# A change to a kernel

A Trainium2 kernel in raw Bass. Each change is traced through the code before it is run; then its result is given, and at the end why.

## The inputs

From the reference program:

~~~python
kernel_name = 'mk_audio_tower_d4_tok_audfeat512_r4_869778'
~~~

The reference program's inputs, by name, type and shape:

~~~text
x: float32 [4, 750, 128]
L0_tok_W: float32 [128, 640]
L0_tok_b: float32 [128]
L0_tok_gamma: float32 [128]
L0_tok_beta: float32 [128]
L0_attn_W_qkv: float32 [128, 256]
L0_attn_gn_qkv_scale: float32 [256]
L0_attn_gn_qkv_bias: float32 [256]
L0_attn_rel_emb: float32 [32, 511]
L0_attn_gn_out_scale: float32 [128]
L0_attn_gn_out_bias: float32 [128]
L0_ffn_rc_w1: float32 [128, 128, 3]
L0_ffn_rc_b1: float32 [128]
L0_ffn_rc_w2: float32 [10, 128, 3]
L0_ffn_rc_b2: float32 [10]
L0_ffn_sh_w1: float32 [512, 128, 9]
L0_ffn_sh_b1: float32 [512]
L0_ffn_sh_w2: float32 [128, 512, 1]
L0_ffn_sh_b2: float32 [128]
L0_ffn_e_w1: float32 [10, 128, 512]
L0_ffn_e_b1: float32 [10, 512]
L0_ffn_e_w2: float32 [10, 512, 128]
L0_ffn_e_b2: float32 [10, 128]
L0_ffn_ln_g: float32 [128]
L0_ffn_ln_b: float32 [128]
L1_attn_Wq: float32 [128, 128]
L1_attn_bq: float32 [128]
L1_attn_Wk: float32 [128, 128]
L1_attn_bk: float32 [128]
L1_ffn_attn_w: float32 [128, 1]
L1_ffn_attn_b: float32 [1]
L1_ffn_gate_w: float32 [128, 8]
L1_ffn_gate_b: float32 [8]
L1_ffn_w1: float32 [8, 128, 512]
L1_ffn_b1: float32 [8, 512]
L1_ffn_w2: float32 [8, 512, 128]
L1_ffn_b2: float32 [8, 128]
L2_attn_W1: float32 [128, 10]
L2_attn_W2: float32 [10, 128]
L2_ffn_router_w: float32 [128, 8]
L2_ffn_router_b: float32 [8]
L2_ffn_Wi: float32 [8, 128, 512]
L2_ffn_Wh: float32 [8, 128, 512]
L2_ffn_b: float32 [8, 512]
L2_ffn_Wo: float32 [8, 128, 128]
L2_ffn_bo: float32 [8, 128]
L3_attn_Wl: float32 [16, 128, 128]
L3_attn_bl: float32 [16, 128]
L3_attn_Wq: float32 [16, 128, 32]
L3_attn_Wk: float32 [16, 128, 32]
L3_attn_Wv: float32 [16, 128, 32]
L3_attn_Wo: float32 [128, 512]
L3_attn_bo: float32 [128]
L3_ffn_Wg: float32 [128, 8]
L3_ffn_W1: float32 [8, 128, 512]
L3_ffn_b1: float32 [8, 512]
L3_ffn_W2: float32 [8, 512, 128]
L3_ffn_b2: float32 [8, 128]
L3_ffn_ln_g: float32 [128]
L3_ffn_ln_b: float32 [128]
L3_ffn_out_g: float32 [128]
L3_ffn_out_b: float32 [128]
~~~

## The kernel

This version passes the check below. Parts that the changes do not touch are left out, as marked.

~~~python
from contextlib import ExitStack
import numpy as np
import concourse.bass as bass
from concourse import mybir
ALU = mybir.AluOpType
ACT = mybir.ActivationFunctionType
AX = mybir.AxisListType
F32 = mybir.dt.float32
BF16 = mybir.dt.bfloat16
U32 = mybir.dt.uint32
F32R = mybir.dt.float32r
P = 128
B = 4
S_IN = 750
CONTEXT = 5
L = S_IN - CONTEXT + 1
HALF = L // 2
# ... lines 18 to 21 left out
TILES = -(-L // P)
LP = TILES * P
LEAD = 8
ZW = LEAD + B * LP
BANK = 512
class Chain:
    def __init__(self, eng, sem, turn=0, per_turn=0):
        self.eng, self.sem, self.base, self.per_turn, self.n = eng, sem, turn * per_turn, per_turn, 0
    def link(self, ins):
        self.n += 1
        ins.then_inc(self.sem, 1)
        self.eng.wait_ge(self.sem, self.base + self.n)
    def end(self):
        assert self.n == self.per_turn, (self.n, self.per_turn)
def apart(eng, passed):
    eng.sem_inc(passed, 1)
class Alloc:
# ... lines 39 to 51 left out
    def sb(self, name, shape, dt=F32):
        return self.ctx.enter_context(self.nc.sbuf_tensor(f"{self.stage}_{name}", shape, dt))
    def ps(self, name, shape, dt=F32):
        return self.ctx.enter_context(self.nc.psum_tensor(f"{self.stage}_{name}", shape, dt))
    def sem(self, name):
        self.used.append(self.ctx.enter_context(self.nc.semaphore(f"{self.stage}_{name}")))
        return self.used[-1]
    def sems(self, name, n):
        return [self.sem(f"{name}{i}") for i in range(n)]
def h_chunk(hT, b, half):
    return hT[:, bass.ds(b * L + half * HALF, HALF)]
def z_chunk(zT, b, half, shift=0):
# ... lines 64 to 69 left out
        filled = a.sem("filled")
# ... lines 71 to 89 left out
def token_conv(nc, io, K):
    hT = K["hT"]
    with ExitStack() as ctx:
# ... lines 93 to 95 left out
        cols = a.sb("cols", [P, 3])
        stats = a.sb("stats", [P, 2 * B * 6])
# ... lines 98 to 100 left out
        x_in, w_in = a.sem("x_in"), a.sem("w_in")
        conv_done, acc_used, y_done, var_done, sd_done, chain = (a.sem(n) for n in (
# ... lines 103 to 122 left out
        def _(act):
            act.sem_inc(acc_used, 2)
            act.wait_ge(w_in, 32)
            with act.Fori(0, B) as b:
                for half in range(2):
                    act.wait_ge(conv_done, b * 2 + half + 1)
                    nc.scalar.activation(h_chunk(hT, b, half), acc[half][:, 0:HALF], ACT.Relu,
                                         bias=cols[:, 0:1]).then_inc(acc_used, 1)
            act.wait_ge(var_done, 1)
            nc.scalar.activation(s[:, 0:1], mv[:, 1:2], ACT.Sqrt, bias=K["eps5"][:, 0:1]).then_inc(sd_done, 1)
        @block.vector
        def _(dve):
# ... lines 135 to 140 left out
            nc.vector.bn_aggr(mv[:], stats[:]).then_inc(var_done, 1)
            dve.wait_ge(var_done, 1)
            dve.wait_ge(sd_done, 1)
# ... lines 144 to 149 left out
def layer_norm(nc, K, name, src="hT", affine_d=None, add=False):
    hT, zT = K["hT"], K["zT"]
# ... lines 152 to 157 left out
    with ExitStack() as ctx:
# ... lines 159 to 219 left out
        def _(act):
# ... lines 221 to 223 left out
            def copies(c):
                nc.scalar.copy(dev[c][:], d[c % D][:, 0:HALF]).then_inc(act_copied, 1)
            def roots(g):
                act.wait_ge(var_ready, g + 1)
                nc.scalar.activation(sd[g][:], var[:, 0:SUB], ACT.Sqrt, bias=K["eps5"][:, 0:1]).then_inc(sd_ready, 1)
# ... lines 229 to 235 left out
            if affine_d is not None and not add:
                act.wait_ge(beta_in, 16)
                for c, (b, half) in enumerate(CHUNKS):
                    act.wait_ge(scaled, c + 1)
                    nc.scalar.activation(z_chunk(zT, b, half), xn[c % 2][:], ACT.Identity, bias=beta[:, 0:1]).then_inc(moved, 1)
        @block.vector
        def _(dve):
# ... lines 243 to 245 left out
            def invert(g):
                dve.wait_ge(sd_ready, g + 1)
                nc.vector.reciprocal(rstd[g][:], sd[g][:]).then_inc(rstd_ready, 1)
# ... lines 249 to 278 left out
def audio_tower(nc, io, out, scratch):
    with ExitStack() as ctx:
        a = Alloc(nc, ctx, "tower")
        K = {
            "ident": a.sb("ident", [P, P]),
# ... lines 284 to 288 left out
            "zT": a.sb("zT", [P, ZW]),
            "eps5": a.sb("eps5", [P, 1]),
            "eps4": a.sb("eps4", [P, 1]),
# ... lines 292 to 294 left out
        K["gathered"] = a.sems("gathered", B)
        K["scattered3"] = a.sems("scattered3_", 2)
        K["first_back"] = a.sem("first_back")
        K["second_back"] = a.sems("second_back", B)
        load_constants(nc, io, K)
        for n in range(len(STAGES)):
            if n > 0:
                layer_norm(nc, K, f"ln{n}")
            STAGES[n](nc, io, K, scratch)
# ... lines 304 to 309 left out
STAGES[0] = lambda nc, io, K, scratch: token_conv(nc, io, K)
HEADS0 = 8
HD = P // HEADS0
QD = HD // 2
PAIRS = B * HEADS0
REL_L = 256
REL = 2 * REL_L - 2
FAR = L - 1 - REL
SKEW_TILES = REL // P + 1
SKEW_W = [REL - P * t for t in range(SKEW_TILES)]
SKEW_PAD = [-(-w // P) * P for w in SKEW_W]
SKEW_ROW = BANK + P
QUARTER = (L + 3) // 4
QUARTERS = (0, QUARTER, HALF, HALF + QUARTER - 1)
LEFT_PART = (0, 0, 1, 1, 0, 2)
RIGHT_PART = (0, 1, 0, 1, 2, 0)
NPART = len(LEFT_PART)
def split3(nc, c, parts, src, rest, done):
    c.link(nc.vector.tensor_copy(parts[0], src))
    c.link(nc.vector.tensor_tensor(rest, src, parts[0], ALU.subtract))
    c.link(nc.vector.tensor_copy(parts[1], rest))
    c.link(nc.vector.tensor_tensor(rest, rest, parts[1], ALU.subtract))
    nc.vector.tensor_copy(parts[2], rest).then_inc(done, 1)
HIGH_BITS = 0xFFFFF000
def split2(nc, dve, src, masked, hi, lo, high, n):
    nc.vector.tensor_scalar(masked.bitcast(U32), src.bitcast(U32), HIGH_BITS, None, ALU.bitwise_and).then_inc(high, 1)
    dve.wait_ge(high, n)
    nc.vector.tensor_copy(hi, masked)
    return nc.vector.tensor_tensor(lo, src, masked, ALU.subtract)
# ... lines 339 to 341 left out
        mm = nc.tensor.matmul(out, w[i], x[j], start=(start and n == 0),
                              stop=(stop and n == len(terms) - 1))
    return mm
class GroupNorm:
    def __init__(self, a, name, avg, cols, g_ps, eps):
        self.avg, self.cols, self.g_ps, self.eps = avg, cols, g_ps, eps
        self.passed = a.sem(f"{name}_passed")
        self.stats = a.sb(f"{name}_stats", [P, 12])
        self.work = a.sb(f"{name}_work", [P, 8])
        self.mean_in, self.g_mean, self.spread_in, self.g_var, self.sd_done, self.affine_ready = (
            a.sem(f"{name}_{s}") for s in ("mean_in", "g_mean", "spread_in", "g_var", "sd_done", "affine_ready"))
    LINKS = 6
    def dve(self, nc, dve, c, x, n):
        w, g = self.work, self.g_ps
        c.link(nc.vector.bn_stats(self.stats[:, 0:6], x[:, 0:HALF]))
        c.link(nc.vector.bn_stats(self.stats[:, 6:12], x[:, HALF:L]))
        apart(dve, self.passed)
        nc.vector.bn_aggr(w[:, 0:2], self.stats[:]).then_inc(self.mean_in, 1)
        dve.wait_ge(self.mean_in, n + 1)
        dve.wait_ge(self.g_mean, n + 1)
        c.link(nc.vector.tensor_tensor(w[:, 2:3], w[:, 0:1], g[:, 0:1], ALU.subtract))
        nc.vector.scalar_tensor_tensor(out=w[:, 3:4], in0=w[:, 2:3], scalar=w[:, 2:3], in1=w[:, 1:2],
                                       op0=ALU.mult, op1=ALU.add).then_inc(self.spread_in, 1)
        dve.wait_ge(self.sd_done, n + 1)
        c.link(nc.vector.reciprocal(w[:, 5:6], w[:, 4:5]))
        c.link(nc.vector.tensor_tensor(w[:, 6:7], w[:, 5:6], self.cols[:, 0:1], ALU.mult))
        c.link(nc.vector.tensor_tensor(w[:, 7:8], w[:, 6:7], g[:, 0:1], ALU.mult))
        nc.vector.tensor_tensor(w[:, 7:8], self.cols[:, 1:2], w[:, 7:8], ALU.subtract).then_inc(self.affine_ready, 1)
    def pe(self, nc, pe, n):
        pe.wait_ge(self.mean_in, n + 1)
        nc.tensor.matmul(self.g_ps[:, 0:1], self.avg, self.work[:, 0:1], start=True, stop=True).then_inc(self.g_mean, 1)
        pe.wait_ge(self.spread_in, n + 1)
        nc.tensor.matmul(self.g_ps[:, 1:2], self.avg, self.work[:, 3:4], start=True, stop=True).then_inc(self.g_var, 1)
    def act(self, nc, act, n):
        act.wait_ge(self.g_var, n + 1)
        nc.scalar.activation(self.work[:, 4:5], self.g_ps[:, 1:2], ACT.Sqrt, bias=self.eps).then_inc(self.sd_done, 1)
def rel_projection(nc, io, K, scratch, v_tok, rel96, relv):
    zT = K["zT"]
    lhs_d, rhs_d = scratch["rel_lhs"], scratch["rel_rhs"]
    with ExitStack() as ctx:
        a = Alloc(nc, ctx, "relproj")
        w = a.sb("w", [P, 2, P])
        cols = a.sb("cols", [P, 2, 2])
        gavg = a.sb("gavg", [P, P])
        rel16 = a.sb("rel16", [2 * QD, BANK])
        relc = a.sb("relc", [2 * QD, BANK])
        relp = a.sb("relp", [2 * QD, 3, BANK], BF16)
# ... lines 389 to 407 stand in the diff
            sp.dma_start(w[:], io["rel_w"]).then_inc(w_in, 16)
            sp.dma_start(cols[:], io["rel_gn"]).then_inc(w_in, 16)
            sp.dma_start(gavg[:], io["avg8"]).then_inc(w_in, 16)
            sp.dma_start(relv_col[:], io["relv_col"]).then_inc(w_in, 16)
# ... lines 412 to 501 stand in the diff
        self.first = isinstance(m, int) and self.n == 0
        self.early = isinstance(m, int) and self.n < 2
def rel_attention(nc, io, K, scratch, v_tok, rel96, relv):
    with ExitStack() as ctx:
        a = Alloc(nc, ctx, "rel")
        lhs = [a.sb(f"lhs{i}", [2 * NPART * QD, LP], BF16) for i in range(2)]
        rhs = [a.sb(f"rhs{i}", [NPART * QD, LP], BF16) for i in range(2)]
        r_sb = [a.sb(f"r_sb{i}", [P, SKEW_TILES, BANK]) for i in range(2)]
        bias = [[a.sb(f"bias{i}_{t}", [P, SKEW_W[t]]) for t in range(SKEW_TILES)] for i in range(2)]
        probs = [a.sb(f"probs{i}", [P, TILES, LP]) for i in range(2)]
        shear = [[a.sb(f"shear{i}_{t}", [P, SKEW_PAD[t]]) for t in range(SKEW_TILES)] for i in range(2)]
        probsT = [a.sb(f"probsT{i}", [P, TILES, LP]) for i in range(2)]
        shearT = a.sb("shearT", [P, SKEW_TILES, BANK])
        v_pad = [a.sb(f"v_pad{i}", [P, TILES, 2 * HD]) for i in range(2)]
        relv_pad = [a.sb(f"relv_pad{i}", [P, SKEW_TILES, 2 * HD]) for i in range(2)]
        o_sb = a.sb("o_sb", [P, QUARTER])
        nmax = [a.sb(f"nmax{i}", [P, TILES]) for i in range(2)]
        sums = [a.sb(f"sums{i}", [P, TILES]) for i in range(2)]
        rsum = [a.sb(f"rsum{i}", [P, TILES]) for i in range(2)]
        s_ps = [a.ps(f"s_ps{i}", [P, 2 * BANK]) for i in range(2)]
        t_ps = [a.ps(f"t_ps{i}", [P, BANK]) for i in range(2)]
        x_ps = a.ps("x_ps", [P, BANK])
        o_ps = a.ps("o_ps", [P, BANK])
        in_sem = a.sems("pair_in", 2)
        bias_out = [a.sems(f"bias_out{i}_", SKEW_TILES) for i in range(2)]
        bias_in = [a.sems(f"bias_in{i}_", SKEW_TILES) for i in range(2)]
        probs_out, shear_in = a.sems("probs_out", 2), a.sems("shear_in", 2)
        t_copied = a.sems("t_copied", 2)
        names = ("r_full", "r_copied", "a_full", "a_copied", "s_full", "max_ready", "exp_done", "rs_ready",
                 "scaled", "t_full", "v_ready", "o_full", "o_copied", "o_stored", "filled", "passed", "biased")
        (r_full, r_copied, a_full, a_copied, s_full, max_ready, exp_done, rs_ready,
         scaled, t_full, v_ready, o_full, o_copied, o_stored, filled, passed, biased) = (a.sem(n) for n in names)
        NS, T = SKEW_TILES, TILES
        ADDED = 4
        LAG = 2
        def turning(now, old, t):
            return (old, T - LAG + t) if t < LAG else (now, t - LAG)
        blocks_of = [w // P for w in SKEW_PAD]
        block = ctx.enter_context(nc.Block())
        def turns(eng, body):
            t = [Turn(0, k) for k in range(PAIRS)]
            body(t[0], None, None)
            body(t[1], t[0], None)
            body(t[2], t[1], t[0])
            with eng.Fori(0, (PAIRS - 4) // 2) as m:
                for k in range(2):
                    body(Turn(m, k + 3), Turn(m, k + 2), Turn(m, k + 1))
# ... lines 549 to 551 left out
        def sheared(name, slot, t, step, width):
            rows = scratch[name]
            at = (slot * SKEW_TILES + t) * P * SKEW_ROW
            return bass.AP(rows.tensor, rows.offset + at, [[step, P], [1, width]])
        def copy_turned(eng, copy, pair, t, i):
# ... lines 557 to 560 left out
            copy(probsT[pair.slot][:, j0:j0 + T // 2, t * P:(t + 1) * P],
                 t_ps[i][:, 0:T // 2 * P].rearrange("p (j i) -> p j i", i=P)).then_inc(t_copied[i], 1)
        @block.sync
        def _(sp):
            def store_probs(now, t):
                sp.wait_ge(scaled, now.n * T + t + 1)
                sp.dma_start(scratch["rel_probs"][now.slot, t, :, 0:SKEW_W[t]],
                             probs[now.slot][:, t, L - SKEW_W[t]:L]).then_inc(probs_out[now.slot], 16)
            def load_bias(new, old, t):
                sp.wait_ge(bias_out[new.slot][t], new.turn * 16 + 16)
# ... lines 571 to 573 left out
                sp.dma_start(bias[new.slot][t][:], sheared("rel_bias", new.slot, t, SKEW_ROW - 1, SKEW_W[t])
                             ).then_inc(bias_in[new.slot][t], 16)
            def store_output(turn):
                sp.wait_ge(o_copied, turn + 1)
                for q, c0 in enumerate(QUARTERS):
                    c1 = (QUARTERS + (L,))[q + 1]
                    sp.dma_start(scratch["rel_out"][bass.ds(turn, 1), :, c0:c1].squeeze(0),
                                 o_sb[q * 2 * HD:(q + 1) * 2 * HD, 0:c1 - c0]).then_inc(o_stored, 16)
            def body(new, now, old):
                if old is not None and now is not None and not now.early:
                    sp.wait_ge(shear_in[now.slot], now.turn * (16 * NS))
                    apart(sp, passed)
                for t in range(NS):
                    if new is not None:
                        if old is not None:
                            sp.wait_ge(bias_in[new.slot][t], new.turn * 16)
                            apart(sp, passed)
                        sp.wait_ge(r_copied, new.n * NS + t + 1)
                        sp.dma_start(scratch["rel_bias"][new.slot, t, :, 0:SKEW_W[t]], r_sb[new.slot][:, t, 0:SKEW_W[t]]
# ... lines 593 to 597 left out
                    if t == 2 and old is not None and old.slot == 0 and not old.first:
                        store_output(old.turn - 1)
# ... lines 600 to 603 left out
                if now is not None:
                    sp.wait_ge(probs_out[now.slot], now.turn * (16 * NS) + 16 * NS)
# ... lines 606 to 608 left out
                    for t in range(NS):
                        sp.dma_start(shear[now.slot][t][:], sheared("rel_probs", now.slot, t, SKEW_ROW + 1, SKEW_PAD[t])
                                     ).then_inc(shear_in[now.slot], 16)
                if new is None and now is None:
                    store_output(old.turn)
# ... lines 614 to 616 left out
        def _(pool):
# ... lines 618 to 621 left out
            for i in range(2):
                nc.gpsimd.tensor_copy(relv_pad[i][:, :, i * HD:(i + 1) * HD], relv[:]).then_inc(filled, 1)
            def body(new, now, old):
# ... lines 625 to 629 left out
                nc.gpsimd.tensor_copy(v_pad[now.slot][:, :, now.slot * HD:(now.slot + 1) * HD],
                                      v_tok[:, :, bass.ds(now.n * HD, HD)]).then_inc(v_ready, 1)
            turns(pool, body)
        @block.tensor
        def _(pe):
            def position(new, now, old, t):
# ... lines 636 to 640 left out
                if t == 0:
                    pe.wait_ge(in_sem[new.slot], new.turn * 32 + 32)
                nc.tensor.matmul(x_ps[:, 0:SKEW_W[t]], lhs[new.slot][:, t * P:(t + 1) * P], rel96[:, 0:SKEW_W[t]],
                                 start=True, stop=True).then_inc(r_full, 1)
            def scores(now, t):
# ... lines 646 to 648 left out
                for c0, c1 in ((0, BANK), (BANK, L)):
                    first = L
                    mm = nc.tensor.matmul(s_ps[i][:, c0:c1], lhs[now.slot][0:NPART * QD, t * P:(t + 1) * P],
# ... lines 652 to 654 left out
                        mm = nc.tensor.matmul(s_ps[i][:, first:c1], K["ident"][:], bias[now.slot][t][:, b0:b0 + c1 - first],
                                              start=False, stop=True)
# ... lines 657 to 667 left out
            def turn_shear(new, old, t):
                if t == 0:
                    pe.wait_ge(shear_in[old.slot], old.turn * (16 * NS) + 16 * NS)
# ... lines 671 to 678 left out
            def values(old, tiles):
                if tiles[0] == 0:
# ... lines 681 to 683 left out
                    if old.slot == 0 and not old.first:
                        pe.wait_ge(o_copied, old.turn)
# ... lines 686 to 724 left out
        def _(act):
            def load(pair):
                act.dma_start(lhs[pair.slot][:], scratch["rel_lhs"][bass.ds(pair.n, 1), :, :].squeeze(0)).then_inc(in_sem[pair.slot], 16)
                act.dma_start(rhs[pair.slot][:], scratch["rel_rhs"][bass.ds(pair.n, 1), :, :].squeeze(0)).then_inc(in_sem[pair.slot], 16)
            def copy_position(new, old, t):
                if old is not None:
                    act.wait_ge(bias_out[new.slot][t], new.turn * 16)
                    apart(act, passed)
                act.wait_ge(r_full, new.n * NS + t + 1)
                nc.scalar.copy(r_sb[new.slot][:, t, 0:SKEW_W[t]], x_ps[:, 0:SKEW_W[t]]).then_inc(r_copied, 1)
            def body(new, now, old):
# ... lines 736 to 739 left out
                for t in range(T):
# ... lines 741 to 747 left out
                    if now is not None:
                        act.wait_ge(max_ready, now.n * T + t + 1)
                        if t == 0 and not now.early:
                            act.wait_ge(t_full, now.n * 2 * T - 2 * T)
                            act.wait_ge(probs_out[now.slot], now.turn * (16 * NS))
                            act.wait_ge(rs_ready, now.n * T - T)
                        nc.scalar.activation(probs[now.slot][:, t, 0:L], s_ps[t % 2][:, 0:L], ACT.Exp,
                                             bias=nmax[now.slot][:, t:t + 1],
                                             accum_out=sums[now.slot][:, t:t + 1]).then_inc(exp_done, 1)
                    if old is not None and LAG <= t < NS + LAG:
# ... lines 758 to 762 left out
                        nc.scalar.copy(shearT[:, 0:n, k * P:(k + 1) * P],
                                       x_ps[:, 0:n * P].rearrange("p (j i) -> p j i", j=n)).then_inc(a_copied, 1)
# ... lines 765 to 768 left out
        def _(dve):
            def scale(now, t):
                n = now.n * T + t + 1
                dve.wait_ge(exp_done, n)
                nc.vector.reciprocal(rsum[now.slot][:, t:t + 1], sums[now.slot][:, t:t + 1]).then_inc(rs_ready, 1)
# ... lines 774 to 807 left out
def rel_output(nc, io, K, scratch):
    hT = K["hT"]
    with ExitStack() as ctx:
        a = Alloc(nc, ctx, "relout")
        gavg = a.sb("gavg", [P, P])
        cols = a.sb("cols", [P, 2])
        o = a.sb("o", [P, B, L])
        y = [a.sb(f"y{i}", [P, L]) for i in range(2)]
        g_ps = a.ps("g_ps", [P, BANK])
        gn = GroupNorm(a, "out", gavg[:], cols[:], g_ps, K["eps4"][:, 0:1])
        w_in, scaled, added, chain = (a.sem(n) for n in ("w_in", "scaled", "added", "chain"))
# ... lines 819 to 830 left out
        def _(act):
            for b in range(B):
# ... lines 833 to 836 left out
                nc.scalar.activation(y[b % 2][:], o[:, b, :], ACT.Identity, bias=gn.work[:, 7:8],
                                     scale=gn.work[:, 6:7]).then_inc(scaled, 1)
# ... lines 839 to 848 left out
def stage1(nc, io, K, scratch):
    with ExitStack() as ctx:
        a = Alloc(nc, ctx, "stage1")
        v_tok = a.sb("v_tok", [P, TILES, PAIRS * HD])
        rel96 = a.sb("rel96", [2 * NPART * QD, BANK], BF16)
        relv = a.sb("relv", [P, SKEW_TILES, HD])
        scratch["rel_lhs"] = nc.dram_tensor("rel_lhs", (PAIRS, 2 * NPART * QD, LP), BF16, kind="Internal").ap()
        scratch["rel_rhs"] = nc.dram_tensor("rel_rhs", (PAIRS, NPART * QD, LP), BF16, kind="Internal").ap()
        scratch["rel_bias"] = nc.dram_tensor("rel_bias", (2, SKEW_TILES, P, SKEW_ROW), F32, kind="Internal").ap()
        scratch["rel_probs"] = nc.dram_tensor("rel_probs", (2, SKEW_TILES, P, SKEW_ROW), F32, kind="Internal").ap()
        scratch["rel_out"] = nc.dram_tensor("rel_out", (PAIRS // 2, 2 * HD, L), F32, kind="Internal").ap()
# ... lines 860 to 865 left out
def stage1_layout(f):
    chan = np.arange(2 * P).reshape(HEADS0, 4, QD)
    qk = np.concatenate([chan[:, 0].ravel(), chan[:, 1].ravel()])
    v = chan[:, 2:].ravel()
    gn = np.stack([f["L0_attn_gn_qkv_scale"], f["L0_attn_gn_qkv_bias"]], 1)
    rel = f["L0_attn_rel_emb"]
    col = np.minimum(np.arange(BANK), REL)
    rev = np.where(col < REL, REL - 1 - col, REL)
    relq, relk, relv = rel[:QD], rel[QD:2 * QD], rel[2 * QD:]
# ... lines 875 to 887 left out
HID = 512
HJ = HID // P
def top2_gates(nc, K, a, block, lg, lg_ready, E, gates, pack, pack_ps, packT, gates_d):
# ... lines 891 to 898 left out
    iota_in, found, diff_ready, exp_ready, packed, turned, copied, chain = (a.sem(f"top2_{n}") for n in (
# ... lines 900 to 954 left out
                mm = nc.tensor.transpose(pack_ps[0:W, t * P:(t + 1) * P], gates[:, b * TILES + t, :], K["ident"][:])
            mm.then_inc(turned, 1)
def experts(nc, K, scratch, name, E, kind, weights, b2, gates_d, y, z_parts):
    zT = K["zT"]
    with ExitStack() as ctx:
# ... lines 960 to 972 left out
        w_in = a.sems("w_in", 2)
        rows_in, b_full, y_set, h_full, ex_done, low_done, h_done, o_full, y_done, part_done, high, w_split = (
# ... lines 975 to 1096 left out
ZERO_ROWS = 22
def conv_router(nc, io, K, best, at, xs):
    zT = K["zT"]
    with ExitStack() as ctx:
# ... lines 1101 to 1107 left out
        zeros = a.sb("zeros", [P, ZERO_ROWS * P])
        c_ps = [a.ps(f"c_ps{i}", [P, BANK]) for i in range(2)]
        l_ps = a.ps("l_ps", [P, TILES, E0])
        w_in, filled, zeroed, xs_zero, conv_done, rc_done, l_done, lg_ready, best_ready, found = (a.sem(n) for n in (
# ... lines 1112 to 1114 left out
        def _(sp):
# ... lines 1116 to 1119 left out
            for store, blocks in zip(xs, (NB0, LIST3)):
                per = blocks * SLOT // P
                rows = store.rearrange("(p q) d -> p (q d)", q=per)
                for q in range(0, per, ZERO_ROWS):
                    cols = slice(q * P, min(q + ZERO_ROWS, per) * P)
# ... lines 1125 to 1173 left out
def sorted_experts(nc, io, K, best, at, y, xs, ys):
    zT = K["zT"]
# ... lines 1176 to 1179 left out
    W_BUFS, X_BUFS, Y_BUFS = 4, 4, 3
    PIECE = ZW // B
    with ExitStack() as ctx:
# ... lines 1183 to 1200 left out
        both = a.sb("both", [P, TOK_TILES + 1, E], BF16)
# ... lines 1202 to 1221 left out
        w_in, consts_in, high, z_split, w_split, z_full, z_tok_ready, diff_ready, exp_ready, chain = (
# ... lines 1223 to 1237 left out
        before = sort_c[:, o:o + E * E].rearrange("p (e f) -> p e f", e=E)
# ... lines 1239 to 1305 left out
        def _(pe):
# ... lines 1307 to 1320 left out
            def project(b, i):
                pe.wait_ge(h_done, b * (2 * HJ) + (i * HJ + 2 * HJ))
                pe.wait_ge(y_done, b * 2 + (i + 1))
                for j in range(HJ):
                    mm = nc.tensor.matmul(ob[i][:, 0:HALF], w2[:, j, :], hid[i][:, j, :],
                                          start=(j == 0), stop=(j == HJ - 1))
                mm.then_inc(o_full, 1)
# ... lines 1328 to 1344 left out
            def turn(n):
                pe.wait_ge(x_in[n % X_BUFS], 16 * (n // X_BUFS + 1))
                if n >= 2:
                    pe.wait_ge(xT_ready, n - 1)
                for s in range(2):
                    mm = nc.tensor.transpose(tr[n % 2][:, s * P:(s + 1) * P], x[n % X_BUFS][:, s, :], K["ident"][:])
                mm.then_inc(x_full, 1)
# ... lines 1352 to 1378 left out
                    mm = nc.tensor.transpose(tr[n % 2][:, i * P:(i + 1) * P], zT[:, at_col:at_col + P], K["ident"][:])
# ... lines 1380 to 1407 left out
        def _(act):
# ... lines 1409 to 1433 left out
            for n in range(NB):
                for j in range(HJ):
# ... lines 1436 to 1440 left out
                    nc.scalar.activation(ex[:, j, :], bank[:, j % 2 * SLOT:(j % 2 + 1) * SLOT], ACT.Exp,
                                         bias=w[n % W_BUFS][:, W_B1 + j:W_B1 + j + 1]).then_inc(ex_done, 1)
# ... lines 1443 to 1447 left out
        def _(dve):
# ... lines 1449 to 1454 left out
            def split_rows(b):
# ... lines 1456 to 1458 left out
                cols = slice(b * PIECE, (b + 1) * PIECE)
# ... lines 1460 to 1582 left out
def sort_layout(E):
    NB = block_count(E)
    thresholds = np.broadcast_to(np.arange(SLOTS_MAX) * SLOT, (E, SLOTS_MAX))
    before = np.where(np.arange(E)[None, :] < np.arange(E)[:, None], SLOT, 0)
    starts = np.broadcast_to((np.arange(NB) * SLOT)[:, None], (NB, E))
    iota = np.broadcast_to(np.arange(E), (TOK_TILES, E))
    row = np.concatenate([v.reshape(-1) for v in (thresholds, before, starts, iota)]).astype(np.float32)
# ... lines 1590 to 1615 left out
def plain_router(nc, io, K, name, E, w_name, b_name, gates_d, pack):
    zT = K["zT"]
    with ExitStack() as ctx:
# ... lines 1619 to 1621 left out
        bias = a.sb("bias", [P, E])
# ... lines 1623 to 1627 left out
        w_in, l_done, lg_ready = (a.sem(n) for n in ("w_in", "l_done", "lg_ready"))
# ... lines 1629 to 1654 left out
def listed_experts(nc, io, K, keep, y, xs, ys):
    zT = K["zT"]
# ... lines 1657 to 1659 left out
    BUFS = 4
    LOOPED = (NB - 3) // BUFS
    with ExitStack() as ctx:
# ... lines 1663 to 1695 left out
        wg_in, consts_in, l_full, lg_ready, best_ready, found, diff_ready, exp_ready, chain = (a.sem(n) for n in (
# ... lines 1697 to 1701 left out
        w_in = a.sems("w_in", BUFS)
# ... lines 1703 to 1709 left out
        before = sort_c[:, o:o + E * E].rearrange("p (e f) -> p e f", e=E)
# ... lines 1711 to 1781 left out
        def _(pe):
# ... lines 1783 to 1794 left out
                    mm = nc.tensor.transpose(tr[n % 2][:, i * P:(i + 1) * P], zT[:, at_col:at_col + P], K["ident"][:])
# ... lines 1796 to 1804 left out
            def turn(n, s, slot, loads):
                pe.wait_ge(x_in[slot], loads)
                pe.wait_ge(xT_ready, n + 1)
                for i in range(2):
                    mm = nc.tensor.transpose(tr[s][:, i * P:(i + 1) * P], x[slot][:, i, :], K["ident"][:])
                mm.then_inc(x_full, 1)
# ... lines 1811 to 1863 left out
        def _(act):
# ... lines 1865 to 1870 left out
            for n in range(NB):
                if n >= 2:
                    act.wait_ge(s_full, n - 1)
                for j in range(HJ):
# ... lines 1875 to 1877 left out
                    gelu = nc.scalar.activation(hid[n % 2][:, j, :], bank[:, j % 2 * SLOT:(j % 2 + 1) * SLOT], ACT.Gelu_apprx_tanh,
                                                bias=w[n % BUFS][:, W_B1 + j:W_B1 + j + 1])
# ... lines 1880 to 1973 left out
def stage8(nc, io, K, scratch):
    with ExitStack() as ctx:
        a = Alloc(nc, ctx, "stage8")
        y = a.sb("y", [P, B * L])
        keep = a.sb("keep", [P, B * LP])
# ... lines 1979 to 1984 left out
                nc.vector.tensor_copy(keep[:], K["zT"][:, LEAD:ZW]).then_inc(kept, 1)
# ... lines 1986 to 1991 left out
def sort_layout3():
    thresholds = np.broadcast_to(np.arange(SLOTS_MAX) * SLOT, (E3, SLOTS_MAX))
    before = np.where(np.arange(E3)[None, :] < np.arange(E3)[:, None], SLOT, 0)
    starts = np.broadcast_to((np.arange(NB3) % LIST3 * SLOT)[:, None], (NB3, E3))
    iota = np.broadcast_to(np.arange(E3), (TOK_TILES, E3))
    row = np.concatenate([v.reshape(-1) for v in (thresholds, before, starts, iota)]).astype(np.float32)
# ... lines 1998 to 2009 left out
def dense_attention(nc, io, K, name, w_name, b_name, scale, row_tiles, rows):
    hT, zT = K["hT"], K["zT"]
    with ExitStack() as ctx:
# ... lines 2013 to 2015 left out
        R = row_tiles * P // 2 - P // 2 + rows
        HB = T // 2
        w = a.sb("w", [P, 2, R])
        bias = a.sb("bias", [R, 2])
        z_tok = a.sb("z_tok", [P, B, T, P])
        qk = [a.sb(f"qk{j}", [R, B, LP]) for j in range(2)]
# ... lines 2022 to 2043 left out
        def _(pe):
            def project(b):
                for j in range(2):
                    for half in range(2):
                        k = b * 4 + j * 2 + half
                        if k >= 2:
                            pe.wait_ge(p_copied, k - 1)
                        nc.tensor.matmul(o_ps[half][0:R, 0:HALF], w[:, j, :], z_chunk(zT, b, half),
                                         start=True, stop=True).then_inc(p_full, 1)
                for i in range(2):
                    if b > 0:
                        pe.wait_ge(zt_copied, (b - 1) * 2 + i + 1)
                    for j in range(HB):
                        at = LEAD + b * LP + (i * HB + j) * P
                        mm = nc.tensor.transpose(t_ps[i][:, j * P:(j + 1) * P], zT[:, at:at + P], K["ident"][:])
                    mm.then_inc(zt_full, 1)
# ... lines 2060 to 2073 left out
            def turn(n):
                pe.wait_ge(scaled, n + 1)
                for i in range(2):
                    if n == 0:
                        pe.wait_ge(zt_copied, (B - 1) * 2 + i + 1)
                    else:
                        pe.wait_ge(t_copied, (n - 1) * 2 + i + 1)
                    for j in range(HB):
                        k = i * HB + j
                        mm = nc.tensor.transpose(t_ps[i][:, j * P:(j + 1) * P], probs[n % PROBS][:, k * P:(k + 1) * P],
                                                 K["ident"][:])
                    mm.then_inc(t_full, 1)
# ... lines 2086 to 2108 left out
        def _(act):
            def take(b):
                for j in range(2):
                    for half in range(2):
                        act.wait_ge(p_full, b * 4 + j * 2 + half + 1)
                        nc.scalar.activation(qk[j][:, b, half * HALF:(half + 1) * HALF], o_ps[half][0:R, 0:HALF], ACT.Identity,
                                             bias=bias[:, j:j + 1], scale=(scale, 1.0)[j]).then_inc(p_copied, 1)
# ... lines 2116 to 2140 left out
            def keep(b):
                for i in range(2):
                    dve.wait_ge(zt_full, b * 2 + i + 1)
                    nc.vector.tensor_copy(z_tok[:, b, i * HB:(i + 1) * HB, :],
                                          t_ps[i][:, 0:HB * P].rearrange("p (j i) -> p j i", i=P)).then_inc(zt_copied, 1)
# ... lines 2146 to 2183 left out
    low = np.stack([f["L2_attn_W1"], f["L2_attn_W2"].T], 1)
# ... lines 2185 to 2195 left out
    zT = K["zT"]
# ... lines 2197 to 2203 left out
        row = a.sb("row", [1, L])
# ... lines 2205 to 2215 left out
        g_ps = a.ps("g_ps", [P, BANK])
        w_ps = a.ps("w_ps", [P, BANK])
        w_in, s_full, exp_in, exp_done, row_ready, b_full, pooled_ready, g_full, gexp_in, gexp_done, wts_ready, w_full, chain, chain2, filled = (
            a.sem(n) for n in ("w_in", "s_full", "exp_in", "exp_done", "row_ready", "b_full", "pooled_ready", "g_full",
                               "gexp_in", "gexp_done", "wts_ready", "w_full", "chain", "chain2", "filled"))
# ... lines 2221 to 2283 left out
    hT, zT = K["hT"], K["zT"]
# ... lines 2285 to 2292 left out
        w_in = a.sems("w_in", 2)
# ... lines 2294 to 2378 left out
RING = 5
# ... lines 2380 to 2390 left out
    hT, zT = K["hT"], K["zT"]
# ... lines 2392 to 2396 left out
        bias = a.sb("bias", [P, E2, 4])
# ... lines 2398 to 2410 left out
        g_ps = [a.ps(f"g_ps{i}", [P, BANK]) for i in range(RING)]
        b_ps = a.ps("b_ps", [P, BANK])
        o_ps = [a.ps(f"o_ps{i}", [P, BANK]) for i in range(2)]
        w_in = a.sems("w_in", 2)
# ... lines 2415 to 2683 left out
        w_in, m_full, b_full, m_copied, bv_ready, o_full, shifted, chain = (a.sem(n) for n in (
            "w_in", "m_full", "b_full", "m_copied", "bv_ready", "o_full", "shifted", "chain"))
# ... lines 2686 to 2761 left out
def causal_attention(nc, io, K, merged, wo):
    hT, zT = K["hT"], K["zT"]
    with ExitStack() as ctx:
        a = Alloc(nc, ctx, "caus")
        T = TILES
        K_S, K_T = 3 * D3, 3 * D3 + 2
# ... lines 2768 to 2775 left out
        v_tok = [a.sb(f"v_tok{i}", [P, T, P]) for i in range(2)]
# ... lines 2777 to 3048 left out
            nc.vector.tensor_copy(identb[:], K["ident"][:]).then_inc(filled, 1)
# ... lines 3050 to 3167 left out
    scratch = {}
# ... lines 3169 to 3171 left out
~~~

## The check

Each version is built for the chip and then run in the instruction-level simulator with its race detector on. The run must end, and the outputs must be finite and agree with the reference within bounds. A version can fail by a data race, a semaphore race, a deadlock, NaN or inf, wrong values, a read of memory that it has not written, or a refusal by the build. The simulator fills memory that was never written with NaN and refuses most reads of bytes that still belong to an earlier tile. The race detector takes semaphore waits and drains, with what follows from them, as order. Queue order serves between TensorE's matmuls and transposes, except in the row-tile case below; on another engine it does not order a compute instruction's write after an earlier compute instruction's read, whatever the distance. It also counts as data races, when nothing orders them, two engines on one PSUM bank and 32-partition quadrant, reads included; two matmuls from different row tiles of one tiling mode into one bank and quadrant; and two Pool instructions in which different Q7 cores both read or both write the same 16 partitions, the cores being counted from each operand's start partition. A wait on an engine's compute instruction covers its earlier compute instructions. Most reads of SBUF or PSUM bytes last written under another tensor's name are refused, padding included.

## Change 1, to the kernel above

~~~diff
--- before.py
+++ after.py
@@ -389,19 +389,23 @@
         relv0 = a.sb("relv0", [P, HD])
         relv_col = a.sb("relv_col", [P, 1])
         zeros = a.sb("zeros", [P, SKEW_ROW])
-        qk = a.sb("qk", [P, LP])
+        qk = [a.sb(f"qk{i}", [P, LP]) for i in range(2)]
         rest = a.sb("rest", [P, LP])
-        parts = a.sb("parts", [P, 3, LP], BF16)
-        v = a.sb("v", [P, LP])
-        qk_ps = a.ps("qk_ps", [P, 2 * BANK])
-        v_ps = a.ps("v_ps", [P, 2 * BANK])
+        parts = [a.sb(f"parts{i}", [P, 3, LP], BF16) for i in range(2)]
+        v = [a.sb(f"v{i}", [P, LP]) for i in range(2)]
+        stats = [a.sb(f"stats{i}", [P, 12]) for i in range(2)]
+        work = [a.sb(f"work{i}", [P, 8]) for i in range(2)]
+        RING = 3
+        x_ps = [a.ps(f"x_ps{i}", [P, 2 * BANK]) for i in range(RING)]
         turn_ps = a.ps("turn_ps", [P, 2 * BANK])
-        g_ps = [a.ps(f"g_ps{i}", [P, BANK]) for i in range(2)]
-        gn = [GroupNorm(a, ("qk", "v")[j], gavg[:], cols[:, j, :], g_ps[j], K["eps4"][:, 0:1]) for j in range(2)]
-        x_ps = (qk_ps, v_ps)
-        w_in, proj_done, norm_done, split_done, turned, turn_used, chain, filled, stacked, rel_in, rel_split, zeroed, rel_stacked, once = (
+        def group_cols(i):
+            return turn_ps[:, LP + 2 * i:LP + 2 * i + 2]
+        w_in, proj_done, norm_done, split_done, turned, turn_used, chain, filled, rel_in, rel_split, zeroed, rel_stacked, once = (
             a.sem(n) for n in ("w_in", "proj_done", "norm_done", "split_done", "turned", "turn_used", "chain",
-                               "filled", "stacked", "rel_in", "rel_split", "zeroed", "rel_stacked", "once"))
+                               "filled", "rel_in", "rel_split", "zeroed", "rel_stacked", "once"))
+        stat, mean_in, g_mean, spread_in, g_var, sd_done, affine_ready = (a.sem(n) for n in (
+            "stat", "mean_in", "g_mean", "spread_in", "g_var", "sd_done", "affine_ready"))
+        stacked = a.sems("stacked", 2)
         block = ctx.enter_context(nc.Block())
         @block.sync
         def _(sp):
@@ -412,90 +416,158 @@
             sp.dma_start(rel16[:], io["rel16"]).then_inc(rel_in, 16)
             sp.dma_start(relv[:], io["relv"]).then_inc(rel_in, 16)
             sp.dma_start(relv0[:], io["relv0"]).then_inc(rel_in, 16)
-            sp.wait_ge(filled, 3)
-            for name in ("rel_bias", "rel_probs"):
-                for slot in range(2):
-                    for t in range(SKEW_TILES):
-                        sp.dma_start(scratch[name][slot, t], zeros[:]).then_inc(zeroed, 16)
             sp.wait_ge(rel_split, 1)
             for side in range(2):
                 for s in range(NPART):
                     row = (side * NPART + s) * QD
                     sp.dma_start(rel96[row:row + QD, :], relp[side * QD:side * QD + QD, RIGHT_PART[s], :]
                                  ).then_inc(rel_stacked, 16)
-            with sp.Fori(0, B) as b:
-                sp.wait_ge(split_done, b + 2)
+            zero_at = [(name, slot, t) for name in ("rel_bias", "rel_probs") for slot in range(2) for t in range(SKEW_TILES)]
+            sp.wait_ge(filled, 5)
+            for b in range(B):
+                for name, slot, t in zero_at[b::B]:
+                    sp.dma_start(scratch[name][slot, t], zeros[:]).then_inc(zeroed, 16)
+                sp.wait_ge(split_done, b + 1)
                 for s in range(NPART):
                     for row, src in ((s, 0), (s + NPART, 1)):
-                        sp.dma_start(lhs_d[bass.ds(b * HEADS0, HEADS0), row * QD:row * QD + QD, :],
-                                     parts[src * 64:src * 64 + 64, LEFT_PART[s], :]).then_inc(stacked, 16)
-            sp.wait_ge(stacked, B * 3 * NPART * 16 + 16)
-            sp.wait_ge(zeroed, 4 * SKEW_TILES * 16)
+                        sp.dma_start(lhs_d[b * HEADS0:(b + 1) * HEADS0, row * QD:row * QD + QD, :],
+                                     parts[b % 2][src * 64:src * 64 + 64, LEFT_PART[s], :]).then_inc(stacked[b % 2], 16)
+            for i in range(2):
+                sp.wait_ge(stacked[i], B // 2 * 3 * NPART * 16)
+            sp.wait_ge(zeroed, len(zero_at) * 16)
             sp.wait_ge(rel_stacked, 2 * NPART * 16)
         @block.tensor
         def _(pe):
+            def project(i):
+                b, j = i // 2, i % 2
+                if i >= RING:
+                    pe.wait_ge(norm_done, i - RING + 1)
+                x = x_ps[i % RING]
+                nc.tensor.matmul(x[:, 0:BANK], w[:, j, :], zT[:, b * LP + LEAD:b * LP + LEAD + BANK], start=True, stop=True)
+                nc.tensor.matmul(x[:, BANK:L], w[:, j, :], zT[:, b * LP + LEAD + BANK:b * LP + LEAD + L],
+                                 start=True, stop=True).then_inc(proj_done, 1)
+            def groups(i):
+                g = group_cols(i)
+                pe.wait_ge(mean_in, i + 1)
+                nc.tensor.matmul(g[:, 0:1], gavg[:], work[i % 2][:, 0:1], start=True, stop=True).then_inc(g_mean, 1)
+                pe.wait_ge(spread_in, i + 1)
+                nc.tensor.matmul(g[:, 1:2], gavg[:], work[i % 2][:, 3:4], start=True, stop=True).then_inc(g_var, 1)
+            def turn(b):
+                pe.wait_ge(norm_done, 2 * b + 2)
+                if b > 0:
+                    pe.wait_ge(turn_used, b)
+                for t in range(TILES):
+                    mm = nc.tensor.transpose(turn_ps[:, t * P:(t + 1) * P], v[b % 2][:, t * P:(t + 1) * P], K["ident"][:])
+                mm.then_inc(turned, 1)
             pe.wait_ge(w_in, 64)
-            with pe.Fori(0, B) as b:
-                pe.wait_ge(norm_done, b * 2 + 2)
-                for j in range(2):
-                    nc.tensor.matmul(x_ps[j][:, 0:BANK], w[:, j, :], zT[:, bass.ds(b * LP + LEAD, BANK)],
-                                     start=True, stop=True)
-                    nc.tensor.matmul(x_ps[j][:, BANK:L], w[:, j, :], zT[:, bass.ds(b * LP + (LEAD + BANK), L - BANK)],
-                                     start=True, stop=True).then_inc(proj_done, 1)
-                for j in range(2):
-                    gn[j].pe(nc, pe, b)
-                pe.wait_ge(norm_done, b * 2 + 4)
-                pe.wait_ge(turn_used, b + 1)
-                for t in range(TILES):
-                    mm = nc.tensor.transpose(turn_ps[:, t * P:(t + 1) * P], v[:, t * P:(t + 1) * P], K["ident"][:])
-                mm.then_inc(turned, 1)
+            pe.wait_ge(filled, 5)
+            for i in range(2 * B + 2):
+                if i < 2 * B:
+                    project(i)
+                if 1 <= i <= 2 * B:
+                    groups(i - 1)
+                if i >= 3 and i % 2 == 1:
+                    turn((i - 3) // 2)
         @block.scalar
         def _(act):
-            act.sem_inc(norm_done, 2)
-            act.wait_ge(filled, 3)
-            with act.Fori(0, B) as b:
-                for j in range(2):
-                    gn[j].act(nc, act, b)
-                act.wait_ge(gn[0].affine_ready, b + 1)
+            def apply(i):
+                b, j = i // 2, i % 2
+                act.wait_ge(g_var, i + 1)
+                nc.scalar.activation(work[i % 2][:, 4:5], group_cols(i)[:, 1:2], ACT.Sqrt, bias=K["eps4"][:, 0:1]).then_inc(sd_done, 1)
+                act.wait_ge(affine_ready, i + 1)
+                if b >= 2:
+                    if j == 0:
+                        act.wait_ge(split_done, b - 1)
+                    else:
+                        act.wait_ge(turned, b - 1)
+                nc.scalar.activation((qk, v)[j][b % 2][:, 0:L], x_ps[i % RING][:, 0:L], ACT.Identity,
+                                     bias=work[i % 2][:, 7:8], scale=work[i % 2][:, 6:7]).then_inc(norm_done, 1)
+            def keep(b):
+                act.wait_ge(turned, b + 1)
+                nc.scalar.copy(v_tok[:, :, b * P:(b + 1) * P],
+                               turn_ps[:, 0:LP].rearrange("p (t c) -> p t c", t=TILES)).then_inc(turn_used, 1)
+            def store(b):
                 act.wait_ge(split_done, b + 1)
-                nc.scalar.activation(qk[:, 0:L], qk_ps[:, 0:L], ACT.Identity, bias=gn[0].work[:, 7:8],
-                                     scale=gn[0].work[:, 6:7]).then_inc(norm_done, 1)
-                act.wait_ge(gn[1].affine_ready, b + 1)
-                act.wait_ge(turn_used, b + 1)
-                nc.scalar.activation(v[:, 0:L], v_ps[:, 0:L], ACT.Identity, bias=gn[1].work[:, 7:8],
-                                     scale=gn[1].work[:, 6:7]).then_inc(norm_done, 1)
-                act.wait_ge(split_done, b + 2)
                 for s in range(NPART):
-                    act.dma_start(rhs_d[bass.ds(b * HEADS0, HEADS0), s * QD:s * QD + QD, :],
-                                  parts[64:128, RIGHT_PART[s], :]).then_inc(stacked, 16)
+                    act.dma_start(rhs_d[b * HEADS0:(b + 1) * HEADS0, s * QD:s * QD + QD, :],
+                                  parts[b % 2][64:128, RIGHT_PART[s], :]).then_inc(stacked[b % 2], 16)
+            act.wait_ge(filled, 5)
+            for i in range(2 * B + 3):
+                if i < 2 * B:
+                    apply(i)
+                if i >= 3 and i % 2 == 1 and (i - 3) // 2 < B:
+                    keep((i - 3) // 2)
+                if i >= 4 and i % 2 == 0 and (i - 4) // 2 < B:
+                    store((i - 4) // 2)
         @block.vector
         def _(dve):
-            dve.sem_inc(turn_used, 1)
-            dve.sem_inc(split_done, 1)
-            dve.sem_inc(stacked, 16)
+            for x in qk + v:
+                nc.vector.memset(x[:, L:LP], 0.0).then_inc(filled, 1)
             nc.vector.memset(zeros[:], 0.0).then_inc(filled, 1)
-            nc.vector.memset(qk[:], 0.0).then_inc(filled, 1)
-            nc.vector.memset(v[:], 0.0).then_inc(filled, 1)
-            dve.wait_ge(rel_in, 48)
+            dve.wait_ge(filled, 5)
+            once_chain = Chain(dve, once)
+            c = Chain(dve, chain)
+            def relative():
+                dve.wait_ge(rel_in, 48)
+                once_chain.link(nc.vector.tensor_scalar(relc[:], rel16[:], rel16[:, REL:REL + 1], None, ALU.subtract))
+                split3(nc, once_chain, [relp[:, i, :] for i in range(3)], relc[:], rel16[:], rel_split)
+                for t in range(SKEW_TILES):
+                    once_chain.link(nc.vector.tensor_tensor(relv[:, t, :], relv[:, t, :], relv0[:], ALU.subtract))
+            def moments(i):
+                x, st = x_ps[i % RING], stats[i % 2]
+                dve.wait_ge(proj_done, i + 1)
+                c.link(nc.vector.bn_stats(st[:, 0:6], x[:, 0:HALF]))
+                c.link(nc.vector.bn_stats(st[:, 6:12], x[:, HALF:L]))
+                if i >= 2:
+                    dve.wait_ge(norm_done, i - 1)
+                nc.vector.bn_aggr(work[i % 2][:, 0:2], st[:]).then_inc(mean_in, 1)
+                dve.wait_ge(mean_in, i + 1)
+            def deviation(i):
+                wk, g = work[i % 2], group_cols(i)
+                dve.wait_ge(g_mean, i + 1)
+                c.link(nc.vector.tensor_tensor(wk[:, 2:3], wk[:, 0:1], g[:, 0:1], ALU.subtract))
+                nc.vector.scalar_tensor_tensor(out=wk[:, 3:4], in0=wk[:, 2:3], scalar=wk[:, 2:3], in1=wk[:, 1:2],
+                                               op0=ALU.mult, op1=ALU.add).then_inc(spread_in, 1)
+            def affine(i):
+                wk, g, col = work[i % 2], group_cols(i), cols[:, i % 2, :]
+                dve.wait_ge(sd_done, i + 1)
+                c.link(nc.vector.reciprocal(wk[:, 5:6], wk[:, 4:5]))
+                c.link(nc.vector.tensor_tensor(wk[:, 6:7], wk[:, 5:6], col[:, 0:1], ALU.mult))
+                c.link(nc.vector.tensor_tensor(wk[:, 7:8], wk[:, 6:7], g[:, 0:1], ALU.mult))
+                nc.vector.tensor_tensor(wk[:, 7:8], col[:, 1:2], wk[:, 7:8], ALU.subtract).then_inc(affine_ready, 1)
+            def high(b):
+                dve.wait_ge(norm_done, 2 * b + 1)
+                if b >= 2:
+                    dve.wait_ge(stacked[b % 2], b // 2 * 3 * NPART * 16)
+                c.link(nc.vector.tensor_copy(parts[b % 2][:, 0, :], qk[b % 2][:]))
+                c.link(nc.vector.tensor_tensor(rest[:], qk[b % 2][:], parts[b % 2][:, 0, :], ALU.subtract))
+            def middle(b):
+                c.link(nc.vector.tensor_copy(parts[b % 2][:, 1, :], rest[:]))
+            def low(b):
+                c.link(nc.vector.tensor_tensor(rest[:], rest[:], parts[b % 2][:, 1, :], ALU.subtract))
+            def last(b):
+                nc.vector.tensor_copy(parts[b % 2][:, 2, :], rest[:]).then_inc(split_done, 1)
+                dve.wait_ge(split_done, b + 1)
             dve.wait_ge(w_in, 64)
-            c = Chain(dve, once)
-            c.link(nc.vector.tensor_scalar(relc[:], rel16[:], rel16[:, REL:REL + 1], None, ALU.subtract))
-            split3(nc, c, [relp[:, i, :] for i in range(3)], relc[:], rel16[:], rel_split)
             c.link(nc.vector.tensor_tensor(cols[:, 1, 1:2], cols[:, 1, 1:2], relv_col[:], ALU.add))
-            for t in range(SKEW_TILES):
-                c.link(nc.vector.tensor_tensor(relv[:, t, :], relv[:, t, :], relv0[:], ALU.subtract))
-            with dve.Fori(0, B) as b:
-                c = Chain(dve, chain, b, 2 * GroupNorm.LINKS + 4)
-                for j in range(2):
-                    dve.wait_ge(proj_done, b * 2 + j + 1)
-                    gn[j].dve(nc, dve, c, x_ps[j], b)
-                dve.wait_ge(norm_done, b * 2 + 3)
-                dve.wait_ge(stacked, b * (3 * NPART * 16) + 16)
-                split3(nc, c, [parts[:, i, :] for i in range(3)], qk[:], rest[:], split_done)
-                dve.wait_ge(turned, b + 1)
-                nc.vector.tensor_copy(v_tok[:, :, bass.ds(b * P, P)],
-                                      turn_ps[:, 0:LP].rearrange("p (t c) -> p t c", t=TILES)).then_inc(turn_used, 1)
-                c.end()
+            for i in range(2 * B + 2):
+                b, j = i // 2, i % 2
+                if i < 2 * B:
+                    moments(i)
+                if b > 0 and j == 0:
+                    high(b - 1)
+                if b > 0 and j == 1:
+                    low(b - 1)
+                if i < 2 * B:
+                    deviation(i)
+                if b > 0 and j == 0:
+                    middle(b - 1)
+                if b > 0 and j == 1:
+                    last(b - 1)
+                if i < 2 * B:
+                    affine(i)
+                if i == 0:
+                    relative()
 class Turn:
     def __init__(self, m, k):
         self.n, self.slot, self.turn = m * 2 + k, k % 2, m + k // 2
~~~

### Trace

1. Hunks.
- Hunk 1: `qk`, `parts`, `v` become pairs; `stats` and `work` are pairs in place of those of the two `gn`. `x_ps` becomes a ring of 3 two-bank tensors. `g_ps` and `GroupNorm` go; group statistics move into `turn_ps` through `group_cols(i)`. New semaphores replace those of `gn`; `stacked` becomes a pair.
- Hunk 2, sync: zero stores spread over `b`, `filled` wait 5, static loop, waits on `stacked[i]`.
- Hunk 2, tensor: `project`, `groups`, `turn` interleaved over i = 0..9.
- Hunk 2, scalar: `apply`, `keep` (the `turn_ps` copy moved from VectorE), `store`.
- Hunk 2, vector: memsets of `zeros` and, for `qk` and `v`, of the padding only, then `moments`, `high`, `low`, `deviation`, `middle`, `last`, `affine`, `relative`.

2. Numbers. L = 746, HALF = 373, TILES = 6, LP = 768, B = 4, NPART = 6, SKEW_TILES = 510 // 128 + 1 = 4. PSUM: 3 × 2 + 2 = 8 banks, as before (2 + 2 + 2 + 1 + 1). SBUF grows by about 3 + 4.5 + 3 KiB per partition, small beside `probs` and `probsT` (72 KiB) of the later stage.

3. Banks of `turn_ps`. It has 1024 fp32 columns: bank A is 0..511, bank B is 512..1023. The transposes write 0..767, with t = 4, 5 in bank B. `group_cols(i)` is columns 768 + 2i, up to 783, also in bank B. `keep` reads `turn_ps[:, 0:LP]`, both banks, all four quadrants. The Trainium skill, page PSUM — Partial Sum Buffer, states that two different engines on one bank and quadrant collide even at disjoint columns, reads against reads included, and that guarding goes by bank, not by address. Every user of bank B therefore needs an order against every other engine's use.

4. Queue orders.
- PE: P0; P1, G0; P2, G1; P3, G2, T0; P4, G3; P5, G4, T1; and so on to G7 at i = 8 and T3 at i = 9.
- ACT: A0, A1, A2, A3, K0, A4, S0, A5, K1, A6, S1, A7, K2, S2, K3, S3.
- DVE: M0, D0, F0, relative; M1, D1, F1; M2, high0, D2, middle0, F2; M3, low0, D3, last0, F3; and so on.

5. Bank B among group statistics alone. G(i)'s first matmul is read by D(i) after `g_mean`. The second matmul waits for `spread_in`, which follows that read through `c.link`. The Sqrt waits for `g_var`, and F(i) waits for `sd_done` before reading `g[:, 0:1]`. G(i+1) waits for `mean_in >= i+2`, raised by M(i+1), which VectorE issues after the linked read in F(i). This chain is ordered. All matmuls into `g` use `start=True, stop=True`, so cleared written-bits do no harm.

6. T0 against the statistics. Is T0 ordered with bank B's readers? `turn(0)` stands after G2 and has one wait: `pe.wait_ge(norm_done, 2)`, met when A1 applies. G2's second matmul raises `g_var` to 3. That releases `act.wait_ge(g_var, 3)`, and the Sqrt of A2 reads `group_cols(2)[:, 1:2]`, column 773. T0 writes columns 512..767 with no wait on `sd_done >= 3`. In the other direction, A2's Sqrt does not wait for `turned` (only j = 1 with b ≥ 2 does, and after the Sqrt). So a TensorE write and a ScalarE read share bank B unordered. F2's read `tensor_tensor(wk[:, 7:8], wk[:, 6:7], g[:, 0:1], ...)` at column 772 follows `sd_done >= 3` only, so it is unordered with T0 as well. This is a PSUM bank conflict, and the missing order does not depend on timing. It repeats with T1 against A4 and F4, and T2 against A6 and F6.

7. K0 against the statistics. K0 follows the apply of A3 on ScalarE and waits for `turned >= 1`. F3 is complete by then through `affine_ready >= 4`. M4 waits for `proj_done >= 5` and `norm_done >= 3`, then G4 writes column 776 after `mean_in >= 5`. `turn_used` is waited on only in T1, which comes after G4. G4's write and D4's read of column 776 are thus unordered with K0's read of bank B: a second conflict, later than step 6.

8. Deadlock and counts.
- P(i) waits for `norm_done >= i-2`: P3 needs A0, which needs F0, which needs G0, earlier on PE. P7 needs A4, after K0, which needs T0, earlier on PE.
- T1 needs `norm_done >= 4` and `turn_used >= 1`; K0 needs only T0. T3 needs 8 and 3; K2 needs T2 at i = 7.
- A4 waits for `split_done >= 1` (last0 at i = 3). A5 waits for `turned >= 1`.
- S0 precedes A5 and needs last0.
- high2 at i = 6 waits for `norm_done >= 5` and `stacked[0] >= 288`: 12 sync stores plus 6 scalar stores, 18 × 16 = 288. Stores of b = 2 follow `split_done >= 3`, after high2, so only batch 0 can fill that count. high3 at i = 8 needs S1, which precedes A7 and needs last1.
- Final waits: 2 × 288 = 576 per slot; `zeroed` 16 × 16 = 256; `filled` 4 + 1 = 5.

No cycle arises, and each wait has one possible set of increments.

9. Ring and SBUF buffers. `x_ps[i % 3]` is read by `bn_stats` and later by the apply, ordered through `affine_ready`; P(i+3) waits for that apply. `work[i % 2]`: `bn_aggr` of M(i) waits for `norm_done >= i-1`, the apply of i-2 that read columns 6:8, which also covers G(i-2). `qk` slot reuse: A4 waits for last0, after high0's reads. `v` slot reuse: A5 waits for T0. `rest`: high(b) follows `dve.wait_ge(split_done, b)` in `last`. `qk` and `v` padding 746..767 is set by the memsets and 0..745 by the apply, so `high` and the transposes read written bytes. `cols[:, 1, 1:2]` is updated by a linked add after `w_in >= 64`.

10. Build. `Chain(dve, chain)` has base 0 and the loops are static, so the counts rise in step; `end()` is not called. ScalarE may read PSUM, and `keep` reads fp32. Each VectorE instruction takes at most one PSUM tensor input. Semaphore count falls: 14 from `gn` and `stacked` 1 leave, 7 + 2 arrive. The `Alloc` lines 39 to 51 are left out.

11. Weighing. Space, counts, liveness and SBUF reuse close on printed lines, and the values would be right. The fault met first is step 6: the transposes of batch 0 into the second bank of `turn_ps` have no order with the Sqrt and the VectorE read of `group_cols(2)` in that bank. Step 7 follows it. The forecast is a data race by PSUM bank conflict.

Verdict before the run: it fails with a data race (chance of passing: 4 in 100).

### Result

The version failed with a data race.

~~~text
PsumBankConflict: PSUM bank conflict (core 0): Activation READ(relproj_turn_ps) and the earlier PE WRITE(relproj_turn_ps) both use PSUM bank 7, partitions 0-31, and nothing orders them: the earlier instruction is PE instruction #100 and engine Activation is only synchronized with PE instructions through #94.
Prior Instruction I-584 :  PE Matmult out=[dt.float32@relproj_turn_ps_set+640:[[1024, 128], [1, 128]]] in=[dt.float32@tower_ident_set:[[128, 128], [1, 128]], dt.float32@relproj_v0_set+640:[[768, 128], [1, 128]]] start_tensor_calc=True stop_tensor_calc=True is_transpose=True tile_size=(128, 128) tile_position=(0, 0)  update:S[relproj_turned]++1
Current Instruction I-653 : ACT Activation wait:S[relproj_g_var]>=3 out=[dt.float32@relproj_work0_set+4:[[8, 128], [1, 1]]] in=[dt.float32@relproj_turn_ps_set+773:[[1024, 128], [1, 1]], dt.float32@tower_eps4_set:[[1, 128], [1, 1]], 1, 0] func=ActivationFunctionType.Sqrt  update:S[relproj_sd_done]++1
~~~

## Trying a fix

Step 6 found this fault. The earlier PE write at `turn_ps` column 640 is T0's last transpose, PE instruction #100; ScalarE's Sqrt reads column 773 after `g_var` 3, which covers PE only through #94. Moving the columns into `x_ps[i % RING]` also removes step 7's conflict.

~~~diff
--- before.py
+++ after.py
@@ -400,5 +400,5 @@
         turn_ps = a.ps("turn_ps", [P, 2 * BANK])
         def group_cols(i):
-            return turn_ps[:, LP + 2 * i:LP + 2 * i + 2]
+            return x_ps[i % RING][:, LP:LP + 2]
         w_in, proj_done, norm_done, split_done, turned, turn_used, chain, filled, rel_in, rel_split, zeroed, rel_stacked, once = (
             a.sem(n) for n in ("w_in", "proj_done", "norm_done", "split_done", "turned", "turn_used", "chain",
~~~

Columns 768 and 769 lie past L = 746 in the second bank of the projection's own tensor. There M(i), G(i), D(i), the Sqrt, F(i) and the apply follow one another through semaphores, and P(i+3) waits for that apply. `start=True` clears bits, not the projection's data. `turn_ps` keeps only transposes and `keep`, ordered by `turned` and `turn_used`. No count or space changes; the risk is a later fault never reached. Chance of passing: 88 in 100.

The patched version passed the check.

The pass bears out that `group_cols` was what brought the conflict. It also clears step 7's pair, since `turn_ps` now holds the transposes alone. The patched version was not run on a chip. The patch cures the fault: it adds no wait and gives up only the placing of the statistics in `turn_ps`. The columns could have stayed there with added waits around `turn`, `keep` and `groups`, at the price of more order.

## Why change 1 failed

The rule comes from the Trainium skill, page PSUM — Partial Sum Buffer: two engines on one bank and quadrant collide even at disjoint columns. On a chip, overlap in time raises `PSUM_COLLISION` and can give wrong reads (not run). The original kernel kept the statistics in separate `g_ps` banks, so its transposes never shared a bank with them.

The trace in hindsight. The forecast was right, and by the right cause; steps 3 and 6 decided it. One wording is false: step 7 says `turn_used` "is waited on only in T1", but `turn(b)` waits on it for b = 1, 2 and 3. All three follow `groups(4)`, so that finding stands, though the run stopped before reaching it.

The counts hold on recount (8 banks, 288, 576, 256). Step 10 rested partly on the left-out `Alloc` lines; the run shows that the build accepted the kernel. Step 8's liveness and step 11's "the values would be right" were not run to the end for the failing version. The patched version keeps every wait and every count, and its pass supports both.

To carry over. When a change packs small results into spare columns of a PSUM tensor to save banks, map each column to its 512-column fp32 bank. Then check that any two accesses to that bank by different engines in the same 32-partition quadrant are ordered by waits, even where their columns are disjoint. Spare columns of a tensor whose users already follow one another through waits are the safer place.
